# A change to a kernel

A Trainium2 kernel in raw Bass. Each change is traced through the code before it is run; then its result is given, and at the end why.

## The inputs

The reference program's inputs, by name, type and shape:

~~~text
x: float32 [64, 256, 256]
ctx_768: float32 [64, 120, 192]
L0_xattn_Wq: float32 [256, 256]
L0_xattn_Wk: float32 [192, 256]
L0_xattn_Wv: float32 [192, 256]
L0_xattn_Wo: float32 [256, 256]
L0_xattn_bo: float32 [256]
L0_ffn_ln1_g: float32 [256]
L0_ffn_ln1_b: float32 [256]
L0_ffn_w1: float32 [1024, 256]
L0_ffn_b1: float32 [1024]
L0_ffn_ln2_g: float32 [1024]
L0_ffn_ln2_b: float32 [1024]
L0_ffn_w2: float32 [256, 1024]
L0_ffn_b2: float32 [256]
~~~

## The kernel

This version passes the check below. Parts that the changes do not touch are left out, as marked.

~~~python
from contextlib import ExitStack
import numpy as np
import concourse.bass as bass
from concourse import mybir
P = 128
ALU = mybir.AluOpType
ACT = mybir.ActivationFunctionType
AX = mybir.AxisListType
F32 = mybir.dt.float32
F16 = mybir.dt.float16
BF16 = mybir.dt.bfloat16
HEADS = 8
# ... lines 13 to 15 left out
MAGIC = 12582912.0
HALF_ONE = 1536.0
MAGIC_H = MAGIC + float(0x6600)
def live(b, n):
    return not isinstance(b, int) or 0 <= b < n
def after(eng, sem, count):
    if not (isinstance(count, int) and count <= 0):
        eng.wait_ge(sem, count)
def steps(eng, first, last, skew_first, skew_last, body, unroll=2, aside={}):
# ... lines 25 to 36 left out
def xattn_ffn(nc, KV, x, x_t, ctx_t_in, wq, wk, wv, wo, bo, ln1_g, ln1_b, w1, b1, ln2_g, ln2_b, w2, b2, out):
    NB, ROWS, D = x.shape
    KP = ctx_t_in.shape[3]
    F = w1.shape[2]
    T = ROWS // P
    C = D // P
    FC = F // P
    HD = D // HEADS
    HC = HEADS // C
    HALF = P // 2
    RB = ROWS // 32
    SCALE = float(HD) ** -0.5
    NBIAS = 6
    PART = 256
    b1_rows = nc.dram_tensor("b1_rows", [NBIAS, F], BF16, kind="Internal").ap()
    r_rows = nc.dram_tensor("r_rows", [NB, ROWS], F32, kind="Internal").ap()
    with ExitStack() as ctx:
        def sb(name, shape, dt=F32, scope=ctx):
            return scope.enter_context(nc.sbuf_tensor(name, shape, dt))
        def sem(name):
            return ctx.enter_context(nc.semaphore(name))
        banks = ctx.enter_context(nc.psum_tensor("banks", [P, 8, 512], F32))
        bank = [banks[:, n, :] for n in range(4)]
        pair_a = banks[:, 4:6, :]
        pair_b = banks[:, 6:8, :]
        ident_h = sb("ident_h", [P, P], F16)
        ident_b = sb("ident_b", [P, P], BF16)
        ones = sb("ones", [P, P])
        head_map = sb("head_map", [P, C, HC, RB])
        head_row = sb("head_row", [P, C])
        block_row = sb("block_row", [P, RB])
        block_sel = sb("block_sel", [P, RB], F16)
        head_sel = sb("head_sel", [P, C, KP], F16)
        wq_c = sb("wq_c", [P, C, D])
# ... lines 71 to 90 left out
        kv_load = sem("kv_load")
# ... lines 92 to 94 left out
        rows_load = sem("rows_load")
        bias_stored = sem("bias_stored")
# ... lines 97 to 102 stand in the diff
        r_first = sem("r_first")
        s_id = sem("s_id")
        s_map = sem("s_map")
        s_head = sem("s_head")
        wq_sum = sem("wq_sum")
        wq_centred = sem("wq_centred")
# ... lines 109 to 117 left out
        xt_loaded = [sem(f"xt_loaded{p}") for p in range(2)]
# ... lines 119 to 121 left out
        r_stored = [sem(f"r_stored{p}") for p in range(2)]
        r_loaded = [sem(f"r_loaded{p}") for p in range(2)]
# ... lines 124 to 126 left out
        r_done = sem("r_done")
        kvq_ps = sem("kvq_ps")
        q_done = sem("q_done")
# ... lines 130 to 132 left out
        max_done = sem("max_done")
        min_done = sem("min_done")
        nmt_ps = sem("nmt_ps")
# ... lines 136 to 161 left out
        turned = [sem(f"turned{r}") for r in range(4)]
        y_p = bank[0].rearrange("p (t n) -> p t n", t=T)
        sum_p = bank[0].rearrange("p (c n) -> p c n", c=C)
        o_p = bank[1].rearrange("p (c n) -> p c n", c=C)
        r_first_p = bank[0][:, 0:ROWS]
        nmt_first_p = bank[0][:, ROWS:ROWS + P // 2].bitcast(F16)
        nmt_second_p = bank[0][:, 0:P // 2].bitcast(F16)
        nmt_p = bank[3][:, 0:P // 2].bitcast(F16)
        proj = banks[:, 2:4, :]
        k_p = bank[2][:, 0:C * KP].rearrange("p (c n) -> p c n", c=C)
        v_p = bank[3][0:KV, 0:D]
        q_p = proj[:, :, 512 - ROWS:512]
# ... lines 174 to 176 left out
        w2s_p = bank[3][:, 0:D]
# ... lines 178 to 181 left out
        x_r = sb("x_r", [P, 2, T])
        nm_part = sb("nm_part", [P, HC, 32], F16)
        nm_row = sb("nm_row", [P, 32], F16)
        nm_t = sb("nm_t", [P, RB, 32], F16)
        o_t = sb("o_t", [P, 2, C, ROWS])
# ... lines 187 to 260 left out
        xt = sb("xt", [P, 2, C, ROWS], scope=early_mem)
        x_sq = sb("x_sq", [P, 2, T, D], BF16, scope=early_mem)
        x1_sq = sb("x1_sq", [P, 2, T, D], BF16, scope=early_mem)
        r_bc = sb("r_bc", [P, 2, ROWS], scope=early_mem)
# ... lines 265 to 270 left out
        r_diag = sb("r_diag", [P, P, T], scope=early_mem)
# ... lines 272 to 280 left out
        probs = sb("probs", [KV, 2, HC, C, ROWS], scope=late_mem)
        q_t = sb("q_t", [P, 2, C, ROWS], scope=late_mem)
        k_t = sb("k_t", [P, 2, C, KP], scope=late_mem)
        v_sb = sb("v_sb", [KV, 4, D], scope=late_mem)
        log_sum = sb("log_sum", [P, C, ROWS], scope=late_mem)
        inv_sum = sb("inv_sum", [P, C, ROWS], scope=late_mem)
# ... lines 287 to 297 left out
        y2_tiles = [bank[2][:, 0:D], bank[3][:, 0:D]]
        y2_first = [bank[0][:, 0:D], bank[1][:, 0:D]]
        biast_p = bank[3][:, 512 - P:512]
# ... lines 301 to 307 stand in the diff
            return min(b, NB) if isinstance(b, int) else b
        with nc.Block() as block:
            @block.sync
            def _(sp):
                def load_rows():
                    for dst, src in ((g1_bc, ln1_g), (b1n_bc, ln1_b), (b2_bc, b2)):
                        sp.dma_start(dst[:, :], src.rearrange("(a n) -> a n", a=1).to_broadcast([P, D])).then_inc(rows_load, 16)
                def load_bias():
                    sp.dma_start(b1_cols[:, :], b1.rearrange("(p n) -> p n", p=P)).then_inc(b1_load, 16)
                def load_weight(n):
                    part = slice(n % 4 * F * C // 4, (n % 4 + 1) * F * C // 4)
                    raw, src = ((w1_raw, w1), (w2_raw, w2))[n // 4]
                    sp.dma_start(raw[:, :, :].rearrange("p a n -> p (a n)")[:, part],
                                 src.rearrange("p a n -> p (a n)")[:, part]).then_inc(w_load, 16)
                def store_bias():
                    sp.wait_ge(s_b1, 4)
                    for row, parts in ((0, 3), (3, 2), (5, 1)):
                        sp.dma_start(b1_rows[row:row + parts].rearrange("r (p n) -> p r n", p=P),
                                     b1_part[:, 0:parts, :]).then_inc(bias_stored, 16)
                def place_bias():
                    sp.wait_ge(bias_stored, 16 * 3)
                    for k in range(HC):
                        sp.dma_start(bias_mov[32 * k:32 * k + NBIAS, :], b1_rows[:, :]).then_inc(bias_load, 16)
                def load_last():
                    sp.dma_start(wo_sb[:, :, :], wo.rearrange("(c p) n -> p c n", p=P)).then_inc(s_load, 16)
                    sp.dma_start(bo_bc[:, :], bo.rearrange("(a n) -> a n", a=1).to_broadcast([P, D])).then_inc(s_load, 16)
                def load_gains():
                    sp.wait_ge(x_ssq, NB * T)
# ... lines 336 to 342 stand in the diff
                    sp.dma_start(r_rows[b].rearrange("(p t) -> p t", t=T), x_r[:, q, :]).then_inc(r_stored[q], 16)
                def turn_rows(b, r):
                    sp.wait_ge(hq_cast, b + 1)
                    sp.dma_start(h_t[:, b, :, :], hq[:, r, :, :].rearrange("p t n -> p (t n)"), transpose=True).then_inc(turned[r], 16)
                def load_turned(b, q):
                    after(sp, q_done, b - 1)
# ... lines 349 to 362 stand in the diff
                        sp.dma_start(x_in[:, q, :, :], x[b].rearrange("(t p) n -> p t n", p=P)).then_inc(x_loaded[q], 16)
                    b = i + 3
# ... lines 365 to 374 stand in the diff
                        sp.dma_start(xr[:, r, :, :], x[b].rearrange("(t p) n -> p t n", p=P)).then_inc(xr_loaded[r], 16)
                    b, r = i - 4, n
                    if live(b, NB):
# ... lines 378 to 386 stand in the diff
                def ffn(j, n):
                    b, p = j - 2, n % 2
                    after(sp, y2_ps, (b - 3) * T)
                    for t in range(T):
                        sp.wait_ge(gq_done, b * T + t + 1)
                        sp.dma_start(g_t[:, b % 4, t, :, :], nq[:, p, t, :], transpose=True).then_inc(g_turned[p], 16)
                steps(sp, 2, NB - 2, FFN_L0, NB - 4, ffn, 4)
                def store_last(b, t, count):
                    sp.wait_ge(last_out, count)
                    sp.dma_start(out[b].rearrange("(t p) n -> p t n", p=P)[:, t, :], xr[:, b % 4, t, :]).then_inc(last_stored, 16)
# ... lines 397 to 399 left out
                sp.wait_ge(last_stored, 16 * (2 * T + 2))
                for r in range(4):
                    sp.wait_ge(x1_stored[r], NB * 4)
            @block.gpsimd
            def _(pool):
                for n, m in enumerate((ident_h, ident_b)):
                    pool.memset(m[:, :], 0.0).then_inc(s_id, 1)
                    pool.wait_ge(s_id, 2 * n + 1)
                    pool.affine_select(out=m[:, :], in_=m[:, :], compare_op=ALU.not_equal, fill=1.0,
                                       base=0, pattern=[[-1, P]], channel_multiplier=1).then_inc(s_id, 1)
# ... lines 410 to 420 left out
                def bias_here():
# ... lines 422 to 438 left out
                def split_scales(m):
# ... lines 440 to 445 left out
                    pool.tensor_copy(bias_row[:, v, :, 0:3], h_inv[:, v, :].unsqueeze(3).to_broadcast([P, n, T, 3])).then_inc(split_chain, 1)
# ... lines 447 to 449 left out
                    pool.tensor_copy(bias_row[:, v, :, 3:5], h_res[:, v, :].unsqueeze(3).to_broadcast([P, n, T, 2])).then_inc(split_chain, 1)
# ... lines 451 to 458 left out
                    pool.tensor_copy(bias_row[:, v, :, 5], h_res2[:, v, :]).then_inc(split_chain, 1)
                def clear_bias():
# ... lines 461 to 467 stand in the diff
                                       ALU.add).then_inc(xr_done, 1)
                def add_b2(b, r):
                    pool.wait_ge(h_centred, b + 1)
                    pool.tensor_tensor(xr[:, r, :, :], xr[:, r, :, :], b2_bc[:, :].unsqueeze(1).to_broadcast([P, T, D]),
                                       ALU.add).then_inc(b2_done, 1)
                def quantise(b, r):
# ... lines 474 to 476 left out
                    for t in range(T):
                        last = pool.tensor_scalar(h[:, r, t, :], h[:, r, t, :], h_qs[:, q, t:t + 1], MAGIC,
                                                  ALU.mult, ALU.add)
                    last.then_inc(hq_done, 1)
                def scale_rows(b, m):
                    after(pool, h_affine, b - 1)
                    pool.wait_ge(x1_ssq, b * T + T)
                    pool.tensor_tensor(f_ve[:, m, :], f_ssq[:, m, :], var_mul[:, :], ALU.mult).then_inc(f_ve_done, 1)
                    pool.wait_ge(f_ve_done, 2 * b + 1)
                    pool.tensor_tensor(f_ve[:, m, :], f_ve[:, m, :], var_add[:, :], ALU.add).then_inc(f_ve_done, 1)
                    pool.wait_ge(f_ve_done, 2 * b + 2)
                    pool.tensor_tensor(f_r[:, m, :], f_ve[:, m, :], neg_half[:, 0:T], ALU.pow).then_inc(f_r_done, 1)
                def attn(i, n):
# ... lines 490 to 494 left out
                    if live(b, NB):
                        pool.wait_ge(x_ssq, b * T + T)
                        pool.tensor_tensor(x_var[:, q, :], x_dev[:, q, :], inv_d3[:, :], ALU.mult).then_inc(r_chain, 1)
# ... lines 498 to 506 stand in the diff
                    if isinstance(i, int) and i in split_steps:
                        split_steps[i]()
# ... lines 509 to 519 left out
                def store(b, r):
                    pool.wait_ge(out_done, b * T + T)
                    pool.dma_start(out[b].rearrange("(t p) n -> p t n", p=P), res[:, r, :, :],
                                   accum_op=ALU.add).then_inc(stored[r], 16)
                def out_scale(b, r):
                    pool.tensor_tensor(g_dq[:, r, :], g_max[:, r, :], w_out[:, 0:1].to_broadcast([P, T]),
                                       ALU.mult).then_inc(gdq_done, 1)
                def quantise_rows(t, r, scale):
                    p = r % 2
                    pool.tensor_scalar(nq[:, p, t, :], gn[r][:, t, :], scale, HALF_ONE,
                                       ALU.mult, ALU.add).then_inc(gq_done, 1)
# ... lines 531 to 611 left out
                for b, r in ((NB - 4, 0), (NB - 3, 1)):
                    pool.wait_ge(out_done, b * T + T)
                    pool.tensor_tensor(xr[:, r, :, :], xr[:, r, :, :], res[:, r, :, :], ALU.add).then_inc(late_sum, 1)
                for r in range(4):
# ... lines 616 to 624 stand in the diff
                for c in range(C):
# ... lines 626 to 640 stand in the diff
                def mean_magnitude():
                    dve.wait_ge(mag_sum, 1)
                    dve.tensor_scalar(w_mean[:, :], bank[0][:, 0:2], 1.0 / (F * D), CLIP, ALU.mult, ALU.max).then_inc(mean_done, 1)
                    dve.wait_ge(mean_done, 1)
                    dve.reciprocal(w_inv[:, :], w_mean[:, :]).then_inc(mean_done, 1)
                    dve.tensor_scalar(w_out[:, :], w_mean[:, 1:2], 1.0 / QMAX, None, ALU.mult).then_inc(w_out_done, 1)
                def split_bias(n):
                    if n % 2 == 0:
                        after(dve, s_b1, n)
# ... lines 650 to 655 left out
                def invert_scales(n):
                    v = slice(SPLIT[n], SPLIT[n + 1])
                    if n == 2:
                        dve.wait_ge(hq_done, SPLIT[n + 1])
# ... lines 660 to 666 stand in the diff
                    after(dve, nmt_ps, b)
                    dve.wait_ge(raw_ps, b + 1)
                    dve.tensor_reduce(nm_part[:, :, 0:C * RB], blocks_p, AX.X, ALU.max, negate=True,
                                      apply_transpose=True).then_inc(max_done, 1)
                def add_y(b, r):
                    dve.wait_ge(xr_done, b + 1)
                    dve.wait_ge(y_ps, b + 1)
                    dve.tensor_tensor(xr[:, r, :, :], y_p, xr[:, r, :, :], ALU.add).then_inc(x1_done, 1)
                def smallest(b, turned_maxima):
                    dve.wait_ge(nmt_ps, b + 1)
                    dve.tensor_reduce(nm_row[:, :], turned_maxima.rearrange("p (k r) -> p r k", r=32), AX.X, ALU.min).then_inc(min_done, 1)
                    after(dve, sc_ps, b)
                    dve.wait_ge(min_done, b + 1)
                    dve.tensor_tensor(nm_t[:, :, :], nm_row[:, :].unsqueeze(1).to_broadcast([P, RB, 32]),
                                      block_sel[:, :].unsqueeze(2).to_broadcast([P, RB, 32]), ALU.mult).then_inc(nmt_done, 1)
                def weigh(b, p):
                    after(dve, y_ps, b - 1)
                    dve.wait_ge(o_ps, b + 1)
                    dve.wait_ge(inv_done, b + 1)
                    dve.tensor_tensor(o_t[:, p, :, :], o_p, inv_sum[:, :, :], ALU.mult).then_inc(on_done, 1)
                def attn(i, n):
# ... lines 688 to 695 stand in the diff
                        smallest(i, nmt_second_p if isinstance(i, int) and i == 1 else nmt_p)
                    if isinstance(i, int) and i in pieces:
# ... lines 698 to 702 left out
                    if live(b, NB):
                        after(dve, hq_cast, b - 3)
                        dve.wait_ge(x1_ssq, b * T + T)
                        for t in range(T):
                            last = dve.scalar_tensor_tensor(out=h[:, r1, t, :], in0=xr[:, r1, t, :],
                                                            scalar=f_mean[:, q, t:t + 1], in1=g1_bc[:, :],
                                                            op0=ALU.subtract, op1=ALU.mult)
                        last.then_inc(h_centred, 1)
                        dve.wait_ge(f_r_done, b + 1)
                        dve.wait_ge(h_centred, b + 1)
                        for t in range(T):
                            last = dve.scalar_tensor_tensor(out=h[:, r1, t, :], in0=h[:, r1, t, :],
                                                            scalar=f_r[:, q, t:t + 1], in1=b1n_bc[:, :],
                                                            op0=ALU.mult, op1=ALU.add)
                        last.then_inc(h_affine, 1)
# ... lines 718 to 720 left out
                        dve.tensor_reduce(h_max[:, q, :], h[:, r1, :, :], AX.X, ALU.max,
                                          apply_absolute_value=True).then_inc(h_maxed, 1)
                        after(dve, hq_done, b - 1)
                        dve.wait_ge(h_maxed, b + 1)
                        dve.tensor_scalar(h_cl[:, q, :], h_max[:, q, :], CLIP, 1.0 / QMAX,
                                          ALU.max, ALU.mult).then_inc(h_clipped, 1)
                        dve.wait_ge(h_clipped, b + 1)
                        dve.reciprocal(h_qs[:, q, :], h_cl[:, q, :]).then_inc(h_scaled, 1)
# ... lines 729 to 738 stand in the diff
                                          r_bc[:, p, :].rearrange("p (n t) -> p t n", t=T).unsqueeze(1).to_broadcast([P, C, T, P]),
                                          ALU.mult).then_inc(q_done, 1)
# ... lines 741 to 743 left out
                def centre(j, t, n):
                    dve.wait_ge(part_centred, j * T + t + 1)
                    if t == 0:
                        after(dve, gq_done, (j - 3) * T)
                    dve.scalar_tensor_tensor(out=gn[n][:, t, 0:F - PART], in0=u_p[t][:, 0:F - PART], scalar=g_nm[:, n % 2, t:t + 1],
                                             in1=g2_bc[:, 0:F - PART], op0=ALU.add, op1=ALU.mult).then_inc(g_centred, 1)
                    if isinstance(j, int) and j < 4 and t == 0:
                        dve.memset(gn_floor[n], CLIP).then_inc(floor_set, 1)
                def affine_tile(j, t, n):
# ... lines 753 to 760 left out
                    dve.scalar_tensor_tensor(out=gn[n][:, t, :], in0=gn[n][:, t, :], scalar=g_rq[:, p, t:t + 1],
                                             in1=offset, op0=ALU.mult, op1=ALU.add).then_inc(g_affine, 1)
# ... lines 763 to 777 left out
                def statistics(b, r):
                    p = r % 2
                    dve.wait_ge(x1_done, b + 1)
                    for t in range(T):
                        last = dve.bn_stats(f_st[:, p, t, :], xr[:, r, t, :])
                    last.then_inc(x1_stats, 1)
                    dve.wait_ge(x1_stats, 1)
                    for t in range(T):
                        last = dve.bn_aggr(f_mv[:, p, t, :], f_st[:, p, t, :])
# ... lines 787 to 790 left out
                def centre_h(b, r, mean):
                    p = r % 2
                    dve.wait_ge(hq_cast, b - 3)
                    for t in range(T):
                        last = dve.scalar_tensor_tensor(out=h[:, r, t, :], in0=xr[:, r, t, :],
# ... lines 796 to 798 left out
                def affine_h(b, r, between=None):
# ... lines 800 to 802 left out
                    for t in range(T):
                        last = dve.scalar_tensor_tensor(out=h[:, r, t, :], in0=h[:, r, t, :],
# ... lines 805 to 865 left out
            def _(act):
# ... lines 867 to 886 left out
                aside = {W_STEP + 8 + n: (lambda n=n: magnitude(n)) for n in range(4)}
# ... lines 888 to 910 left out
                def last_statistics(p, r):
# ... lines 912 to 914 left out
                    for t in range(T):
                        act.activation(g_dev[:, t, 0:D], xr[:, r, t, :], ACT.Copy, scale=1.0 / D,
# ... lines 917 to 924 left out
                def inverses(b):
                    after(act, on_done, b)
                    act.wait_ge(log_done, b + 1)
                    act.activation(inv_sum[:, :, :], log_sum[:, :, :], ACT.Exp, scale=-1.0).then_inc(inv_done, 1)
                def exponentials(b, p, banks_):
                    after(act, o_ps, b - 1)
                    act.wait_ge(sc_ps, b + 1)
                    for j in banks_:
                        act.activation(probs[:, p, j, :, :], sc_p[0:KV, j, :, :], ACT.Exp, scale=SCALE).then_inc(probs_done, 1)
                def copy_keys_values(b, p, r):
                    after(act, raw_ps, b - 1)
                    act.wait_ge(kvq_ps, b + 1)
                    act.wait_ge(q_done, b + 1)
# ... lines 938 to 953 stand in the diff
                    if live(i - 4, NB):
                        cast_rows(i - 4, n % 4)
                    b = i + 4
                    if live(b, NB):
                        after(act, r_chain, 2 * b - 3)
                        act.wait_ge(x_loaded[p], (b - p) * 8 + 16)
                        for t in range(T):
                            act.activation(x_sq[:, p, t, :], x_in[:, p, t, :], ACT.Copy,
# ... lines 962 to 968 left out
                    if live(i, NB) and not (isinstance(i, int) and i == 0):
                        exponentials(i, p, range(HC))
# ... lines 971 to 1056 left out
                act.activation(nq[:, 1, 1, :], gn[1][:, 1, :], ACT.Copy, scale=g_rq[:, 1, T + 1:T + 2], bias=HALF_ONE).then_inc(late_quant, 1)
# ... lines 1058 to 1064 left out
                act.activation(nq[:, 1, 0, :], gn[3][:, 0, :], ACT.Copy, scale=last_scale[:, 0:1], bias=HALF_ONE).then_inc(first_quant, 1)
# ... lines 1066 to 1068 left out
                    act.dma_start(out[b].rearrange("(t p) n -> p t n", p=P), xr[:, r, :, :]).then_inc(last_stored, 16)
            @block.tensor
            def _(pe):
# ... lines 1072 to 1085 stand in the diff
                    pe.wait_ge(s_load, 16 * 2)
                def sum_magnitudes():
                    pe.wait_ge(mag_done, 4)
                    pe.wait_ge(x1_done, W_STEP + 11)
                    for n in range(2):
                        last = pe.matmul(bank[0][:, 0:2], ones[:, :], w_abs[:, n, :], start=(n == 0), stop=(n == 1))
                    last.then_inc(mag_sum, 1)
                def sum_weights():
                    pe.wait_ge(tern_done, 4)
                    pe.wait_ge(min_done, NB - 1)
                    pe.wait_ge(q_done, NB)
                    pe.wait_ge(v_done, NB)
# ... lines 1098 to 1104 stand in the diff
                        if isinstance(b, int) and b <= FFN_L0:
                            pe.wait_ge(turned[n], 16 * (b // 4) + 16)
                    pe.wait_ge(g_centred, (b - 1) * T + t + 1)
# ... lines 1108 to 1114 left out
                    for m in range(F // 512):
                        cols = slice(m * 512, (m + 1) * 512)
                        last = pe.matmul(u_p[t][:, cols], bias_st[k:k + NBIAS, n // 2, :],
                                         bias_mov[k:k + NBIAS, cols], start=False, stop=True, skip_group_check=True)
                    last.then_inc(u_ps, 1)
                def first_rows_up(t):
# ... lines 1121 to 1125 left out
                    for m in range(F // 512):
                        cols = slice(m * 512, (m + 1) * 512)
                        last = pe.matmul(u_p[t][:, cols], bias_st[32 * t:32 * t + NBIAS, 0, :],
# ... lines 1129 to 1134 left out
                def turn_gelus(b, t):
                    for f in range(FC):
                        last = pe.transpose(late_gt[b][:, t, :].bitcast(F16).rearrange("p (f n) -> p f n", n=P)[:, f, :],
# ... lines 1138 to 1164 left out
                def scores(b, p):
                    after(pe, probs_done, 4 * b)
                    pe.wait_ge(q_done, b + 1)
                    pe.wait_ge(k_done, b + 1)
                    for c in range(C):
                        for j in range(HC):
                            last = pe.matmul(sc_p[:, j, c, :], k_t[strip(j), p, c, :], q_t[strip(j), p, c, :],
                                             start=(c == 0), stop=False, skip_group_check=True)
                    last.then_inc(raw_ps, 1)
                def turn_first_minima():
                    pe.wait_ge(max_done, 1)
                    pe.transpose(nmt_first_p, nm_part[:, :, :].rearrange("p j n -> p (j n)"), ident_h[:, :]).then_inc(nmt_ps, 1)
                def turn_second_minima():
# ... lines 1178 to 1185 stand in the diff
                    pe.wait_ge(q_done, left(b + 2))
                    pe.wait_ge(v_done, left(b + 2))
                    if isinstance(b, int) and b == NB - 1:
                        pe.wait_ge(bt_done, 2)
                    pe.wait_ge(max_done, b + 1)
                    pe.transpose(nmt_p, nm_part[:, :, :].rearrange("p j n -> p (j n)"), ident_h[:, :]).then_inc(nmt_ps, 1)
                def shift(b):
                    pe.wait_ge(nmt_done, b + 1)
                    for c in range(C):
                        for j in range(HC):
                            last = pe.matmul(sc_p[:, j, c, :], head_sel[strip(j), c, :],
                                             nm_t[strip(j), :, :].rearrange("p b r -> p (b r)"),
                                             start=False, stop=(c == C - 1), skip_group_check=True)
                    last.then_inc(sc_ps, 1)
                def values(b, r):
                    after(pe, on_done, b)
                    pe.wait_ge(v_done, b + 1)
                    for c in range(C):
                        for j in range(HC):
                            h_ = HC * c + j
                            last = pe.matmul(o_p[strip(j), c, :], v_sb[:, r, h_ * HD:(h_ + 1) * HD],
                                             probs[:, r % 2, j, c, :], start=True, stop=True, skip_group_check=True)
                    last.then_inc(o_ps, 1)
                def sums(b, p):
                    if isinstance(b, int) and b == W_STEP + 12:
                        pe.wait_ge(mean_done, 1)
                    after(pe, x1_done, b - 1)
                    pe.wait_ge(probs_done, 4 * (b + 1))
                    for c in range(C):
                        for j in range(HC):
                            last = pe.matmul(sum_p[strip(j), c, :], ones[0:KV, 0:HD], probs[:, p, j, c, :],
                                             start=True, stop=True, skip_group_check=True)
                    last.then_inc(sum_ps, 1)
                def first_values(b, p):
                    after(pe, q_done, b)
                    after(pe, v_done, b)
# ... lines 1222 to 1225 left out
                def keys(b, p):
                    after(pe, k_done, b)
# ... lines 1228 to 1230 left out
                    pe.matmul(k_p[:, 1, :], w_kv[low, 2, P:D], ctx_t[low, p, 1, :],
                              start=False, stop=False, skip_group_check=True)
# ... lines 1233 to 1245 stand in the diff
                        pe.wait_ge(on_done, b + 1)
                    for c in range(C):
                        last = pe.matmul(y_p[:, t, :], o_t[:, p, c, t * P:(t + 1) * P],
                                         wo_sb[:, c, :], start=(c == 0), stop=(c == C - 1))
                    if t == T - 1:
                        last.then_inc(y_ps, 1)
                def project(b, p):
                    for t in range(T):
                        project_tile(b, t, p)
# ... lines 1255 to 1261 stand in the diff
                        sums(i - 1, q)
                        values(i - 1, (n + 3) % 4)
# ... lines 1264 to 1275 left out
                    if live(i, NB) and not (isinstance(i, int) and i <= 1):
                        shift(i)
                    if isinstance(i, int) and i == 1:
                        turn_second_minima()
                    if live(i + 2, NB):
                        keys(i + 2, p)
# ... lines 1282 to 1293 stand in the diff
                        project_tile(i - 2, 1, p)
                    if isinstance(i, int) and i == NB - 1:
                        pe.wait_ge(bias_load, 16 * HC)
# ... lines 1297 to 1300 left out
                steps(pe, A0, NB, L0, L1, attn, 4, aside)
# ... lines 1302 to 1381 left out
~~~

## The check

Each version is built for the chip and then run in the instruction-level simulator with its race detector on. The run must end, and the outputs must be finite and agree with the reference within bounds. A version can fail by a data race, a semaphore race, a deadlock, NaN or inf, wrong values, a read of memory that it has not written, or a refusal by the build. The simulator fills memory that was never written with NaN and refuses most reads of bytes that still belong to an earlier tile. The race detector takes semaphore waits and drains, with what follows from them, as order. Queue order serves between TensorE's matmuls and transposes, except in the row-tile case below; on another engine it does not order a compute instruction's write after an earlier compute instruction's read, whatever the distance. It also counts as data races, when nothing orders them, two engines on one PSUM bank and 32-partition quadrant, reads included; two matmuls from different row tiles of one tiling mode into one bank and quadrant; and two Pool instructions in which different Q7 cores both read or both write the same 16 partitions, the cores being counted from each operand's start partition. A wait on an engine's compute instruction covers its earlier compute instructions. Most reads of SBUF or PSUM bytes last written under another tensor's name are refused, padding included.

## Change 1, to the kernel above

~~~diff
--- before.py
+++ after.py
@@ -97,6 +97,7 @@
         bias_load = sem("bias_load")
         b2_done = sem("b2_done")
         s_const = sem("s_const")
+        ones_set = sem("ones_set")
         bias_clear = sem("bias_clear")
         r_spread = sem("r_spread")
         r_spread_ps = sem("r_spread_ps")
@@ -301,7 +302,9 @@
         u_p = [pair_a.rearrange("p a n -> p (a n)"), pair_b.rearrange("p a n -> p (a n)")]
         A0, L0, L1 = -5, 28, NB - 5
         FFN_L0, FFN_L1, FFN_END = 8, NB - 3, NB + 3
-        N_CONST = 7
+        N_CONST = 6
+        WARM = 9
+        FILL = 7
         SPLIT = (0, (NB - 12) // 2, NB - 12, NB)
         W_STEP = 4
         def left(b):
@@ -336,7 +339,7 @@
                     for dst, src in ((g2_bc, ln2_g), (b2n_bc, ln2_b)):
                         sp.wait_ge(kvq_ps, NB)
                         sp.dma_start(dst[:, :], src.rearrange("(a n) -> a n", a=1).to_broadcast([P, F])).then_inc(gains_loaded, 16)
-                aside = {-3: load_last, 0: load_rows, W_STEP - 1: load_bias, W_STEP + 9: store_bias, W_STEP + 13: place_bias, NB - 1: load_gains}
+                aside = {0: load_last, 1: load_rows, W_STEP - 1: load_bias, W_STEP + 9: store_bias, W_STEP + 13: place_bias, NB - 1: load_gains}
                 aside.update({W_STEP + n: (lambda n=n: load_weight(n)) for n in range(8)})
                 def store_r(b, q):
                     sp.wait_ge(r_done, b + 1)
@@ -349,14 +352,20 @@
                     sp.dma_start(ctx_t[:, q, :, :], ctx_t_in[b]).then_inc(ctx_loaded[q], 16)
                     after(sp, h_centred, b - 6)
                     sp.dma_start(xt[:, q, :, :], x_t[b]).then_inc(xt_loaded[q], 16)
+                def load_scales(i, b, p):
+                    after(sp, q_done, b - 1)
+                    sp.wait_ge(r_stored[p], i * 8 - 8 * (1 - p) + 8)
+                    sp.dma_start(r_bc[:, p, :], r_rows[b].rearrange("(a n) -> a n", a=1).to_broadcast([P, ROWS])).then_inc(r_loaded[p], 16)
                 def attn(i, n):
                     p, q = n % 2, 1 - n % 2
                     b = i - 5
                     if live(b, NB):
                         turn_rows(b, (n + 3) % 4)
                     b = i + 5
+                    if isinstance(i, int) and i == -4:
+                        load_turned(0, 0)
+                        sp.wait_ge(kv_load, 16 * 4)
                     if isinstance(i, int) and i == -3:
-                        load_turned(0, 0)
                         load_turned(1, 1)
                     if live(b, NB):
                         after(sp, x_ssq, (b - 1) * T)
@@ -365,10 +374,8 @@
                     if live(b, NB) and not (isinstance(i, int) and i <= -2):
                         load_turned(b, q)
                     b = i + 2
-                    if live(b, NB) and not (isinstance(b, int) and b == 0):
-                        after(sp, q_done, b - 1)
-                        sp.wait_ge(r_stored[p], i * 8 + 16 + 8 * p)
-                        sp.dma_start(r_bc[:, p, :], r_rows[b].rearrange("(a n) -> a n", a=1).to_broadcast([P, ROWS])).then_inc(r_loaded[p], 16)
+                    if live(b, NB) and not (isinstance(b, int) and b <= 2):
+                        load_scales(i, b, p)
                     b, r = i - 1, (n + 3) % 4
                     if live(b, NB):
                         after(sp, x1_stored[r], (b - r) * 4)
@@ -378,9 +385,7 @@
                         sp.wait_ge(b2_done, b + 1)
                         sp.dma_start(out[b].rearrange("(t p) n -> p t n", p=P), xr[:, r, :, :]).then_inc(x1_stored[r], 16)
                     b = i + 3
-                    if isinstance(i, int) and i == -3:
-                        store_r(1, 1)
-                    elif live(b, NB) and not (isinstance(i, int) and i == -2):
+                    if live(b, NB) and not (isinstance(i, int) and i <= -1):
                         store_r(b, q)
                 steps(sp, A0, NB + 5, L0, L1, attn, 4, aside)
                 sp.wait_ge(bias_load, 16 * HC)
@@ -461,7 +466,7 @@
                     pool.memset(bias_row[:, :, :, :], 0.0).then_inc(bias_clear, 1)
                 split_steps = {NB - 6: lambda: split_scales(0), NB - 5: lambda: split_rest(0),
                                NB - 4: lambda: split_scales(1), NB - 3: lambda: split_rest(1)}
-                aside = {-2: clear_bias, -1: bias_here, 1: lambda: pool.wait_ge(rows_load, 16 * 3)}
+                aside = {0: bias_here, 1: clear_bias, 2: lambda: pool.wait_ge(rows_load, 16 * 3)}
                 def add_bo(b, r):
                     pool.wait_ge(xr_loaded[r], (b - r) * 4 + 16)
                     pool.tensor_tensor(xr[:, r, :, :], xr[:, r, :, :], bo_bc[:, :].unsqueeze(1).to_broadcast([P, T, D]),
@@ -498,9 +503,9 @@
                         pool.wait_ge(r_chain, b * 2 + 1)
                         pool.tensor_tensor(x_ve[:, q, :], x_var[:, q, :], eps_t[:, :], ALU.add).then_inc(r_chain, 1)
                         pool.wait_ge(r_chain, b * 2 + 2)
-                        after(pool, r_stored[q], (b - q) * 8 - 16 * (1 - q))
-                        if isinstance(b, int) and b == 2:
-                            pool.wait_ge(r_spread, 1)
+                        after(pool, r_stored[q], (b - q) * 8 - 16 - 16 * (1 - q))
+                        if isinstance(b, int) and b in (2, 3, 4):
+                            pool.wait_ge(r_spread, b - 1)
                         pool.tensor_tensor(x_r[:, q, :], x_ve[:, q, :], neg_half[:, 0:T], ALU.pow).then_inc(r_done, 1)
                     if isinstance(i, int) and i in weight_steps:
                         weight_steps[i]()
@@ -616,9 +621,15 @@
                     pool.wait_ge(stored[r], NB * 4 - 16)
             @block.vector
             def _(dve):
-                dve.memset(ones[:, :], 1.0).then_inc(s_const, 1)
+                dve.memset(ones[:, :], 1.0).then_inc(ones_set, 1)
                 dve.memset(neg_one[:, :], -HALF_ONE).then_inc(s_const, 1)
                 dve.memset(nm_part[:, :, :], 0.0).then_inc(s_sel, 1)
+                dve.wait_ge(s_map, 2)
+                dve.tensor_reduce(head_row[:, :], head_map[:, :, :, :], AX.XY, ALU.add).then_inc(s_head, 1)
+                dve.tensor_reduce(block_row[:, :], head_map[:, :, :, :].rearrange("p c j b -> p b c j"), AX.XY, ALU.add).then_inc(s_head, 1)
+                dve.wait_ge(s_head, 2)
+                dve.tensor_copy(head_sel[:, :, :], head_row[:, :].unsqueeze(2).to_broadcast([P, C, KP])).then_inc(s_head, 1)
+                dve.tensor_copy(block_sel[:, :], block_row[:, :]).then_inc(s_head, 1)
                 dve.wait_ge(s_sel, 1)
                 dve.wait_ge(wq_sum, 1)
                 dve.wait_ge(wq_load, 16)
@@ -626,15 +637,12 @@
                     dve.scalar_tensor_tensor(out=wq_c[:, c, :], in0=bank[1][:, 0:D], scalar=-1.0 / D, in1=wq_sb[:, c, :],
                                              op0=ALU.mult, op1=ALU.add).then_inc(wq_centred, 1)
                 dve.wait_ge(s_id, 2)
-                dve.wait_ge(r_done, 1)
-                dve.tensor_tensor(r_diag[:, :, :], ident_h[:, :].unsqueeze(2).to_broadcast([P, P, T]),
-                                  x_r[:, 0, :].unsqueeze(1).to_broadcast([P, P, T]), ALU.mult).then_inc(r_spread, 1)
-                dve.wait_ge(s_map, 2)
-                dve.tensor_reduce(head_row[:, :], head_map[:, :, :, :], AX.XY, ALU.add).then_inc(s_head, 1)
-                dve.tensor_reduce(block_row[:, :], head_map[:, :, :, :].rearrange("p c j b -> p b c j"), AX.XY, ALU.add).then_inc(s_head, 1)
-                dve.wait_ge(s_head, 2)
-                dve.tensor_copy(head_sel[:, :, :], head_row[:, :].unsqueeze(2).to_broadcast([P, C, KP])).then_inc(s_head, 1)
-                dve.tensor_copy(block_sel[:, :], block_row[:, :]).then_inc(s_head, 1)
+                def spread_scales(b):
+                    after(dve, r_spread_ps, b)
+                    dve.wait_ge(r_done, b + 1)
+                    dve.tensor_tensor(r_diag[:, :, :], ident_h[:, :].unsqueeze(2).to_broadcast([P, P, T]),
+                                      x_r[:, b % 2, :].unsqueeze(1).to_broadcast([P, P, T]), ALU.mult).then_inc(r_spread, 1)
+                spread_scales(0)
                 dve.wait_ge(s_head, 4)
                 def rows_here():
                     dve.wait_ge(rows_load, 16 * 3)
@@ -660,7 +668,7 @@
                         dve.tensor_scalar(h_dq[:, v, :], h_dq[:, v, :], w_mean[:, 0:1], None, ALU.mult).then_inc(scale_done, 1)
                     dve.wait_ge(scale_done, n + 1)
                     dve.reciprocal(h_inv[:, v, :], h_dq[:, v, :]).then_inc(scale_inv, 1)
-                aside = {1: rows_here, W_STEP + 12: mean_magnitude}
+                aside = {2: rows_here, W_STEP + 12: mean_magnitude}
                 pieces = {NB - 7: lambda: invert_scales(0), NB - 6: lambda: invert_scales(1)}
                 pieces.update({W_STEP + 4 + n: (lambda n=n: split_bias(n)) for n in range(4)})
                 def largest(b):
@@ -688,8 +696,10 @@
                     p, q = n % 2, 1 - n % 2
                     r1, r2 = (n + 1) % 4, (n + 2) % 4
                     if isinstance(i, int) and i == -1:
+                        spread_scales(1)
                         largest(0)
                         smallest(0, nmt_first_p)
+                        spread_scales(2)
                     elif live(i, NB) and not (isinstance(i, int) and i == 0):
                         largest(i)
                     if live(i, NB) and not (isinstance(i, int) and i == 0):
@@ -729,10 +739,10 @@
                     b = i + 2
                     if live(b, NB):
                         after(dve, raw_ps, b - 1)
-                        if isinstance(b, int) and b == 0:
-                            dve.wait_ge(r_first, 1)
+                        if isinstance(b, int) and b <= 2:
+                            dve.wait_ge(r_first, b + 1)
                         else:
-                            dve.wait_ge(r_loaded[p], (b + p) * 8)
+                            dve.wait_ge(r_loaded[p], (b + p) * 8 - 16)
                         dve.wait_ge(kvq_ps, b + 1)
                         dve.tensor_tensor(q_t[:, p, :, :].rearrange("p m (t n) -> p m t n", t=T),
                                           q_p.rearrange("p m (t n) -> p m t n", t=T),
@@ -938,16 +948,23 @@
                     act.activation(k_t[:, p, :, :], k_p, ACT.Copy).then_inc(k_done, 1)
                     after(act, o_ps, b - 3)
                     act.activation(v_sb[:, r, :], v_p, ACT.Copy).then_inc(v_done, 1)
-                def copy_first_scales():
-                    act.wait_ge(r_spread_ps, 1)
-                    act.activation(r_bc[:, 0, :], r_first_p, ACT.Copy).then_inc(r_first, 1)
-                aside[-3] = copy_first_scales
+                def copy_first_scales(b):
+                    act.wait_ge(r_spread_ps, b + 1)
+                    after(act, q_done, b - 1)
+                    act.activation(r_bc[:, b % 2, :], r_first_p, ACT.Copy).then_inc(r_first, 1)
+                aside[-4] = lambda: copy_first_scales(0)
+                aside[-2] = lambda: copy_first_scales(1)
                 def attn(i, n):
                     p, q = n % 2, 1 - n % 2
-                    if live(i + 1, NB):
+                    if isinstance(i, int) and i == 0:
+                        exponentials(0, 0, range(HC // 2))
+                    if live(i + 1, NB) and not (isinstance(i, int) and i == -1):
                         copy_keys_values(i + 1, q, (n + 1) % 4)
+                    if isinstance(i, int) and i == -2:
+                        copy_keys_values(0, 0, 0)
                     if isinstance(i, int) and i == 0:
-                        exponentials(0, 0, range(HC))
+                        copy_first_scales(2)
+                        exponentials(0, 0, range(HC // 2, HC))
                     if live(i - 1, NB):
                         logarithms(i - 1)
                         inverses(i - 1)
@@ -1072,14 +1089,17 @@
                 low, high = slice(0, HALF), slice(HALF, P)
                 def strip(j):
                     return slice(32 * j, 32 * j + 32)
-                pe.wait_ge(s_const, N_CONST)
+                pe.wait_ge(ones_set, 1)
+                for n in range(WARM):
+                    pe.matmul(bank[2][:, 0:P], ones[:, :], ones[:, :], start=True, stop=True)
                 pe.wait_ge(wq_load, 16)
                 for c in range(C):
                     last = pe.matmul(bank[1][:, 0:D], ones[:, :], wq_sb[:, c, :], start=(c == 0), stop=(c == C - 1))
                 last.then_inc(wq_sum, 1)
-                pe.wait_ge(s_id, 4)
                 pe.wait_ge(kv_load, 16 * 4)
-                pe.wait_ge(wq_centred, C)
+                def other_constants():
+                    pe.wait_ge(s_const, N_CONST)
+                    pe.wait_ge(s_id, 4)
                 def row_maps():
                     pe.wait_ge(s_head, 4)
                 def last_loads():
@@ -1098,7 +1118,7 @@
                     for f in range(FC):
                         last = pe.matmul(w2s_p, ident_b[:, :], w2_t[:, f, :], start=(f == 0), stop=(f == FC - 1))
                     last.then_inc(w2s_ps, 1)
-                aside = {-2: row_maps, 0: last_loads, W_STEP + 12: sum_magnitudes}
+                aside = {-3: other_constants, -2: row_maps, 1: last_loads, W_STEP + 12: sum_magnitudes}
                 def rows_up(b, t, n):
                     if t == 0:
                         pe.wait_ge(bt_done, b + 2 - n % 2)
@@ -1178,8 +1198,9 @@
                     pe.wait_ge(log_done, 1)
                     pe.wait_ge(max_done, 2)
                     pe.transpose(nmt_second_p, nm_part[:, :, :].rearrange("p j n -> p (j n)"), ident_h[:, :]).then_inc(nmt_ps, 1)
-                def spread_first_scales():
-                    pe.wait_ge(r_spread, 1)
+                def spread_first_scales(b):
+                    pe.wait_ge(r_spread, b + 1)
+                    after(pe, r_first, b)
                     pe.matmul(r_first_p, ones[:, :], r_diag[:, :, :].rearrange("p n t -> p (n t)"),
                               start=True, stop=True).then_inc(r_spread_ps, 1)
                 def turn_minima(b):
@@ -1233,13 +1254,19 @@
                     for m in range(C):
                         pe.matmul(k_p[:, m, :], w_kv[:, 0, m * P:(m + 1) * P], ctx_t[:, p, 0, :],
                                   start=False, stop=(m == C - 1), skip_group_check=True)
+                def query_part(b, m, p):
+                    if m == 0:
+                        if isinstance(b, int) and b == 0:
+                            pe.wait_ge(wq_centred, C)
+                        pe.wait_ge(xt_loaded[p], (b - p) * 8 + 16)
+                    for c in range(C):
+                        last = pe.matmul(q_p[:, m, :], wq_c[:, c, m * P:(m + 1) * P],
+                                         xt[:, p, c, :], start=(c == 0), stop=(c == C - 1))
+                    if m == C - 1:
+                        last.then_inc(kvq_ps, 1)
                 def queries(b, p):
-                    pe.wait_ge(xt_loaded[p], (b - p) * 8 + 16)
                     for m in range(C):
-                        for c in range(C):
-                            last = pe.matmul(q_p[:, m, :], wq_c[:, c, m * P:(m + 1) * P],
-                                             xt[:, p, c, :], start=(c == 0), stop=(c == C - 1))
-                    last.then_inc(kvq_ps, 1)
+                        query_part(b, m, p)
                 def project_tile(b, t, p):
                     if t == 0:
                         pe.wait_ge(log_done, left(b + 2))
@@ -1255,7 +1282,10 @@
                 def attn(i, n):
                     p, q = n % 2, 1 - n % 2
                     if isinstance(i, int) and i == -1:
+                        for m in range(FILL):
+                            pe.matmul(bank[1][:, 0:P], ones[:, :], ones[:, :], start=True, stop=True)
                         scores(0, 0)
+                        spread_first_scales(1)
                     elif live(i, NB) and not (isinstance(i, int) and i == 0):
                         scores(i, p)
                     if live(i - 1, NB):
@@ -1282,12 +1312,17 @@
                         if isinstance(i, int) and i == 1:
                             shift(1)
                         if isinstance(i, int) and i == -2:
-                            spread_first_scales()
+                            spread_first_scales(0)
                         if isinstance(i, int) and i == -1:
                             turn_first_minima()
-                        queries(i + 2, p)
-                    if isinstance(i, int) and i == -1:
-                        shift(0)
+                            query_part(1, 0, 1)
+                            shift(0)
+                            query_part(1, 1, 1)
+                            spread_first_scales(2)
+                            for m in range(FILL):
+                                pe.matmul(bank[1][:, 0:P], ones[:, :], ones[:, :], start=True, stop=True)
+                        else:
+                            queries(i + 2, p)
                     if isinstance(i, int) and i == NB - 2:
                         sum_weights()
                     if isinstance(i, int) and i == NB - 1:
~~~

### Trace

1. The hunks, in order.
 - A new semaphore `ones_set`; `N_CONST` goes from 7 to 6; `WARM` and `FILL` are added.
 - SP: `load_last` and `load_rows` move later. `load_scales` starts at b=3 and `store_r` at b=3. `load_turned(0,0)` moves to i=-4, with a `kv_load` wait.
 - Pool: asides move later; the `r_stored` and `r_spread` counts before writing `x_r` change.
 - DVE: the head maps move earlier; `spread_scales(b)` now runs for b=0,1,2; the `r_first` and `r_loaded` counts change.
 - ACT: `copy_first_scales(b)` runs for b=0,1,2 (bank 0 to `r_bc`); `copy_keys_values(0)` moves to i=-2; `exponentials(0)` is split in half.
 - PE: warm matmuls go to bank 2 and filler to bank 1; waits move; `spread_first_scales(b)` runs for three batches in bank 0; `query_part` interleaves with `shift(0)`.

2. Does an aside run before or after its step's body? `steps` is left out. `sum_magnitudes` at W_STEP+12 waits `x1_done, W_STEP+11`, which needs the projection of batch W_STEP+10. PE projects batch i-2 in the body of step i (`project_tile(i - 2, 1, p)`), so that comes from body W_STEP+12. The unchanged kernel would block itself if asides came first, so asides follow the body.

3. ACT order is therefore: body -4 (statistics of 0), copy(0), body -3, body -2 with `copy_keys_values(0, 0, 0)`, copy(1), body -1, body 0. Could copy(1) block `scores(0,0)`? That needs `k_done` 1, which is issued before copy(1). PE then reaches `spread_first_scales(1)`, which needs `r_spread` 2 and `r_first` 1. DVE's `spread_scales(1)` stands before `largest(0)` and waits only for `r_spread_ps` 1 and `r_done` 2. No cycle appears here.

4. Stores of r. With SP's `i <= -1` skipped, slot 1 receives b=3,5,7 and slot 0 receives b=4,6.
 - `load_scales` at i=1, p=1 waits 8-0+8=16 (store 3). At i=2, p=0 it waits 16-8+8=16 (store 4). At i=3 it waits 32 (store 5).
 - DVE waits `(b + p) * 8 - 16`: b=3 gives 16, b=4 gives 16, b=5 gives 32. These match the loads.
 - Pool before overwriting `x_r`: b=3 and b=4 give 0, b=5 gives 16 (store 3), b=6 gives 16 (store 4). The values for b=2,3,4 overwrite slots last read by spreads 0,1,2, and `r_spread, b - 1` gives 1,2,3. All agree.

5. `r_diag` and `r_bc`. A new `r_diag` waits `r_spread_ps, b`, so PE has read the old one. copy(2) overwrites slot 0 after `q_done` 1. Load 3 overwrites slot 1 after `q_done` 2, which follows `r_first` 2. These are closed.

6. Bank 1 and bank 2 fillers. Bank 1 was read by the DVE centring; `query_part(0,0,0)` waits `wq_centred, C` at i=-2, before the first FILL at i=-1. WARM writes bank 2 before any reader, and later PE writes have queue order. `ones` is covered by `ones_set`. The constants removed from the start are awaited in aside -3, before the transpose at -1.

7. Bank 0 at PE step -1. The order is `scores(0, 0)`, `spread_first_scales(1)`, keys of batch 1, `turn_first_minima()`, `query_part(1, 0, 1)`, `shift(0)`, `query_part(1, 1, 1)`, `spread_first_scales(2)`. `r_first_p` is `bank[0][:, 0:ROWS]` and `nmt_first_p` is `bank[0][:, ROWS:ROWS + P // 2]`. They have disjoint columns in one 2 KiB bank and cover all four quadrants. The Trainium skill's PSUM page says two engines in one bank and quadrant collide even on disjoint columns, and reads against reads collide too.

8. Is ACT's copy(1), which reads bank 0, ordered before the transpose that writes bank 0? The transpose waits `max_done, 1`. That comes from `largest(0)`, which waits `raw_ps` 1. Earlier on DVE, `spread_scales(1)` waits `r_spread_ps` 1 and `r_done` 2. `raw_ps` 1 carries `q_done` 1 and `k_done` 1. `q_done` 1 carries `r_first` 1, which is copy(0); `k_done` 1 carries ACT only up to `copy_keys_values(0)`, before copy(1). `r_done` 2 needs the statistics of batch 1, from ACT body -3, also earlier.

9. Can another PE wait at step -1 carry copy(1)? `keys(1, 1)` waits `k_done` 1, and `first_values` waits for `q_done` and `v_done` of b. With b=1 both counts are 1, again reached before copy(1). Some lines there are left out. However, `r_first` never exceeded 1 in the unchanged code, so an untouched wait on it cannot ask for 2. The printed wait for `r_first` 2 is in `spread_first_scales(2)`, after the transpose, and DVE waits for it only at `q_t(1)`, after `smallest(0)`.

10. So once `spread_first_scales(1)` completes, ACT may read bank 0 while PE writes `nmt_first_p` there. DVE's `smallest(0, nmt_first_p)` also reads bank 0 after `nmt_ps` 1, with no wait on copy(1). In the earlier version the only bank-0 copy was copy(0), and `r_first` → `q_done` → `scores` → `max_done` put it before the transpose. The new batch 1 copy lacks that chain.

11. Remaining bank-0 uses. Spread(2) waits `r_first` 2 and `r_spread` 3, the latter following DVE's minimum; this is closed. `sums(0)` waits `probs_done` 4, whose second half follows copy(2) on ACT; also closed. The split exponentials still give `HC` increments. PE's interleaved `shift(0)` waits `nmt_done` 1, and DVE produces that before blocking on spread 2.

12. Weighing: semaphore counts and deadlock checks close on the printed lines. The unordered pair in bank 0, ACT copy(1) against PE's first-minima transpose (and against DVE's minimum), stays open. In time the copy probably ends before DVE's long reduction, so values would likely be right, but the detector asks for order through waits. The forecast is a data race from a PSUM bank conflict.

Verdict before the run: it fails with a data race (chance of passing: 17 in 100).

### Result

The version failed with a data race.

~~~text
PsumBankConflict: PSUM bank conflict (core 0): PE WRITE(banks) and the earlier Activation READ(banks) both use PSUM bank 0, partitions 0-31, and nothing orders them: the earlier instruction is Activation instruction #21 and engine PE is only synchronized with Activation instructions through #16.
Prior Instruction I-4302 : ACT Activation wait:S[r_spread_ps]>=2 out=[dt.float32@r_bc_set+256:[[512, 128], [1, 256]]] in=[dt.float32@banks_set:[[4096, 128], [1, 256]], 0, 1, 0] func=ActivationFunctionType.Copy  update:S[r_first]++1
Current Instruction I-6538 :  PE Matmult wait:S[max_done]>=1 out=[dt.float16@banks_set+512:[[8192, 128], [1, 128]]] in=[dt.float16@ident_h_set:[[128, 128], [1, 128]], dt.float16@nm_part_set:[[128, 128], [1, 128]]] start_tensor_calc=True stop_tensor_calc=True is_transpose=True tile_size=(128, 128) tile_position=(0, 0)  update:S[nmt_ps]++1
~~~

## Trying a fix

Steps 8 to 10 already found this fault. Activation instruction #21 is `copy_first_scales(1)`, with its wait for `r_spread_ps` 2; the PE write is `turn_first_minima`, where PE is synchronized with Activation only through #16. The transpose needs a wait for `r_first` 2.

~~~diff
--- before.py
+++ after.py
@@ -1193,4 +1193,5 @@
                     last.then_inc(raw_ps, 1)
                 def turn_first_minima():
+                    pe.wait_ge(r_first, 2)
                     pe.wait_ge(max_done, 1)
                     pe.transpose(nmt_first_p, nm_part[:, :, :].rearrange("p j n -> p (j n)"), ident_h[:, :]).then_inc(nmt_ps, 1)
~~~

`r_first` 2 puts the batch 1 copy before the transpose, and `nmt_ps` then carries it to the minimum on DVE. The copy needs only `r_spread_ps` 2, issued earlier on PE, and ACT work that needs `q_done` 1, so no cycle appears. The third increment comes after `r_spread_ps` 3, later than the new wait. What remains is a second fault in early ACT or SP lines that the first one hid. Chance of passing: 85 in 100.

The patched version passed the check.

The pass confirms that the wait for `r_first` 2 orders the copy before the transpose, without a deadlock, and that no second fault was hidden; the patched version was not run on a chip. It cures the fault and keeps the whole change, giving up any overlap of the transpose with copy 1. The forecast's "needs only" is false: earlier ACT work also has `act.wait_ge(kvq_ps, b + 1)` and a wait for `x_loaded`.

## Why change 1 failed

The deciding rule, in the check, counts two engines on one PSUM bank and quadrant, when nothing orders them, as a conflict even on disjoint columns. Before the change the lines were safe because the one copy's `r_first` 1 feeds `q_done`, then the scores, then `max_done`.

A chip can be harmed: the Trainium skill's PSUM page says colliding accesses are not arbitrated, raise an error and return wrong data. Whether these two overlap in time is not run.

The trace in hindsight. Steps 7 to 10 decided it: the shared bank, then the chain behind `max_done` that stops before copy 1. The recounts hold: load waits 16, 16, 32; DVE waits 16, 16, 32; Pool counts 0, 0, 16, 16.

The result settles step 9's doubt that left-out lines might order copy 1 before the transpose. Step 10's second pair, `smallest(0, nmt_first_p)` against copy 1, was open by the same chain; in the patched version `nmt_ps` 1 comes after the wait for `r_first` 2 and closes it too. Step 2 inferred the left-out `steps`. Step 12's "probably ends before DVE's long reduction" is a guess, not run.

To carry over. When a one-time PSUM read is repeated for later batches, trace for each new read whether the next access to that bank and quadrant by each other engine, read or write, waits, directly or through a chain of waits, on that read or on a compute instruction or drain its engine issues after it; disjoint columns do not help.
